# A change to a kernel

A Trainium2 kernel in raw Bass. Each change is traced through the code before it is run; then its result is given, and at the end why.

## The inputs

The reference program's inputs, by name, type and shape:

~~~text
x: float32 [3125, 256]
src: int32 [100000]
dst: int32 [100000]
edge_attr_64: float32 [100000, 64]
edge_type_16: int32 [100000]
edge_weight1: float32 [100000, 1]
L0_gnn_W1: float32 [320, 256]
L0_gnn_b1: float32 [256]
L0_gnn_W2: float32 [256, 256]
L0_gnn_b2: float32 [256]
L0_gnn_Wg: float32 [320, 256]
L0_gnn_bg: float32 [256]
L0_gnn_gamma: float32 [256]
L0_gnn_beta: float32 [256]
L0_mix_W_qk: float32 [2, 256, 256]
L0_mix_b_qk: float32 [2, 256]
L0_mix_W_v: float32 [256, 256]
L0_mix_b_v: float32 [256]
L0_mix_gamma: float32 [256]
L0_mix_beta: float32 [256]
L0_ffn_router_w: float32 [8, 256]
L0_ffn_w1: float32 [8, 256, 256]
L0_ffn_b1: float32 [8, 256]
L0_ffn_w2: float32 [8, 256, 256]
L0_ffn_b2: float32 [8, 256]
L1_gnn_weight: float32 [16, 256, 256]
L1_mix_Wq: float32 [256, 256]
L1_mix_Wkv: float32 [512, 256]
L1_mix_Wproj: float32 [256, 256]
L1_mix_bproj: float32 [256]
L1_ffn_W_gat: float32 [256, 16]
L1_ffn_att_src: float32 [4, 4]
L1_ffn_att_dst: float32 [4, 4]
L1_ffn_b_gat: float32 [16]
L1_ffn_ln_gamma: float32 [16]
L1_ffn_ln_beta: float32 [16]
L1_ffn_W1: float32 [4, 256, 512]
L1_ffn_b1: float32 [4, 512]
L1_ffn_W2: float32 [4, 512, 256]
L1_ffn_b2: float32 [4, 256]
L1_ffn_edge_index: int32 [2, 65536]
~~~

## The kernel

This version passes the check below. Parts that the changes do not touch are left out, as marked.

~~~python
import concourse.bass as bass
from concourse import mybir
from contextlib import ExitStack
F32, F32R, I32 = mybir.dt.float32, mybir.dt.float32r, mybir.dt.int32
ALU, ACT = mybir.AluOpType, mybir.ActivationFunctionType
AX = mybir.AxisListType
NODES, D, EDGES, DE = 3125, 256, 100000, 64
TP = 125
NT = NODES // TP
GROUP = 5
KB = D // 128
HALVES = ((0, 313), (313, 312))
GC = GROUP * TP
ET = 128
SUP = 4
ES = ET * SUP
NSUP = -(-EDGES // ES)
NET = NSUP * SUP
# ... lines 19 to 23 left out
AGGW = 2 * WRAP
# ... lines 25 to 27 left out
GH = 4
# ... lines 29 to 105 left out
def stage_norm(c, tag, groups):
    nc = c.nc
    ctx = ExitStack()
    with ctx:
# ... lines 110 to 122 left out
        who, seen = [], [0, 0]
# ... lines 124 to 165 left out
        with nc.Block() as block:
# ... lines 167 to 190 left out
            def _(dve):
# ... lines 192 to 197 left out
                step(dve.tensor_tensor(c.C[:, :, :], c.X[:, :, :], bc(mean[:, :], 2, D), ALU.subtract))
# ... lines 199 to 253 left out
                                pe.wait_ge(ev[e], t * nev[e] + nev[e] + n)
                            else:
                                e, n = who[max(j for j in range(len(groups)) if j % banks == i % banks)]
                                pe.wait_ge(ev[e], t * nev[e] + n)
                            for b in range(KB):
                                last = pe.matmul(c.ps[1 + i % banks][0:TP, 0:g["n"]], stage_t[:, u, b, :],
                                                 g["w"][:, b, :], start=(b == 0), stop=(b == KB - 1))
                            last.then_inc(prod, 1)
def stage_edges(c, tag, relational):
    nc = c.nc
    ctx = ExitStack()
    W = D if relational else 2 * D
    BODY = 2 * SUP
    NB = NET // BODY
    with ctx:
        def sb(name, shape, dt=F32):
            return c.sb(tag + name, shape, dt, ctx=ctx)
        base_i, base_f = sb("base_i", [128, NSUP], I32), sb("base_f", [128, NSUP])
        src_i, rel = sb("src_i", [128, NET], I32), sb("rel", [128, NET])
        dst_i, neg = sb("dst_i", [128, NET], I32), sb("neg", [128, NET])
        far, far_i, most = sb("far", [1, 1]), sb("far_i", [1, 1], I32), sb("most", [128, 1])
        idx = sb("idx", [128, 2, SUP], I32)
        G = c.big[:, KB * AGGW:KB * AGGW + 2 * SUP * W].rearrange("p (j q w) -> p j q w", j=2, q=SUP)
        near_hot = sb("near_hot", [128, 2, WIN])
        far_hot = c.big[:, KB * AGGW + 2 * SUP * 2 * D + 2 * ES:][:, 0:2 * FAR_WIN].rearrange("p (j n) -> p j n", j=2)
        wide_iota = c.big[:, KB * AGGW + 2 * SUP * 2 * D + 2 * ES + 2 * FAR_WIN:][:, 0:FAR_WIN]
        def window(s, j):
            if s is sems[0]:
                return WIN, near_hot, c.ps[6 + j].rearrange("p (b n) -> p b n", b=KB)[:, :, 0:WIN]
            return FAR_WIN, far_hot, c.psum[:, 6:6 + KB, 0:FAR_WIN]
        loads = [(base_i[:, :], c.i["dst_base"]), (src_i[:, :], c.i["src_t"]), (dst_i[:, :], c.i["dst_t"])]
        if relational:
            type_i, norm = sb("type_i", [128, NET], I32), sb("norm", [128, NET])
            loads += [(type_i[:, :], c.i["type_t"]), (norm[:, :], c.i["norm_t"])]
        else:
            wb_hi, wb_lo = sb("wb_hi", [128, W], F32R), sb("wb_lo", [128, W], F32R)
            w2_hi, w2_lo = sb("w2_hi", [128, KB, D], F32R), sb("w2_lo", [128, KB, D], F32R)
            b2_parts, two = sb("b2_parts", [128, D], F32R), sb("two", [128, 128], F32R)
            parts = sb("attr_parts", [128, 2, ES], F32R)
            attr = c.big[:, KB * AGGW + 2 * SUP * W:][:, 0:2 * ES].rearrange("p (j e) -> p j e", j=2)
            Z, gate = sb("Z", [128, 2, W]), sb("gate", [128, 2, D])
            hT_hi, hT_lo = sb("hT_hi", [128, 2, KB, 128], F32R), sb("hT_lo", [128, 2, KB, 128], F32R)
            msg = sb("msg", [128, 2, D])
            w2_in = Z[:, 0, :].rearrange("p (b n) -> p b n", b=KB)
            loads += [(Z[0:DE, 1, :], c.i["edge_w0"]), (Z[DE:2 * DE, 1, :], c.i["edge_w0"]), (w2_in, blocks(c.i["w2_0"])),
                      (gate[:, 0, :], c.i["b2_0"])]
        loaded, prep, maxed, turned, flag, zeroed, first_done, cut = (
            c.sem(tag + n) for n in ("loaded", "prep", "maxed", "max_turned", "flag", "zeroed", "first_done", "cut"))
        names = ("idx_ready", "G_in0", "G_in1", "hot_ready", "hot_used", "added", "attr_in0",
                 "attr_in1", "attr_rounded", "attr_ready", "z_ready", "zs_ready", "z_turned",
                 "h_rounded", "h_ready", "gate_ready", "core_ready", "msg_ready", "shifted")
        if relational:
            names = ("idx_ready", "G_in0", "G_in1", "hot_ready", "hot_used", "added", "shifted")
        sems = [{n: c.sem(f"{tag}{n}_{j}") for n in names} for j in range(2)]
        begun_adding, begun_gathering = c.sem(tag + "begun_adding"), c.sem(tag + "begun_gathering")
        table = c.table1 if relational else c.table0
        def loop(step):
            def whole(eng):
                for u in range(-3, BODY):
                    step(0, u)
                with eng.Fori(1, NB - 1) as k:
                    for u in range(BODY):
                        step(k, u)
                for u in range(BODY + 3):
                    step(NB - 1, u)
            return whole
        def at(k, u):
            k, u = k + u // BODY, u % BODY
            if isinstance(k, int) and not 0 <= k < NB:
                return None
            return k, u, k * BODY + u, k * 2 + u // SUP, u // SUP, u % SUP
        def sp_pass(sp, s, p):
            if not relational:
                with sp.Fori(0, NSUP // 2) as k:
                    for j in range(2):
                        sp.wait_ge(s["attr_ready"], p * NSUP + k * 2 + j + 1)
                        for half in range(2):
                            c.fence(sp)
                            sp.dma_start(attr[half * DE:(half + 1) * DE, j, :],
                                         c.i["attr_t"][:, bass.ds((k * 2 + j) * ES, ES)]).then_inc(s[f"attr_in{j}"], 16)
# ... lines 334 to 339 stand in the diff
                    else:
                        pool.wait_ge(s["zs_ready"], p * NET + (k * 2 + j) * SUP + SUP)
                    pool.sem_inc(begun_gathering, 1)
                    for q in range(SUP):
                        pool.indirect_dma_start(G[:, j, q, :], None, table,
                                                bass.IndirectOffsetOnAxis(idx[:, j, q:q + 1], 0)).then_inc(
                            s[f"G_in{j}"], 16)
        def pe_pass(pe, s, p):
            def edge_part(a):
                k, u, i, sp_, j, q = a
                if q == 0:
                    pe.wait_ge(s["attr_ready"], p * NSUP + sp_ + 3)
                pe.wait_ge(s["zs_ready"], p * NET + i + 2 * SUP - 1)
                tile = parts[:, j, q * ET:(q + 1) * ET]
                pe.matmul(c.ps[u % 2], tile, wb_hi[:, :], start=True, stop=False)
                pe.matmul(c.ps[u % 2], tile, wb_lo[:, :], start=False, stop=True).then_inc(s["z_ready"], 1)
            def turn(a):
                k, u, i, sp_, j, q = a
                pe.wait_ge(s["zs_ready"], p * NET + i + 2 * SUP + 1)
                pe.wait_ge(s["h_ready"], p * NET + i + 1)
                for b in range(KB):
                    last = pe.transpose(c.ps[2 + u % 2][:, b * 128:(b + 1) * 128], Z[:, u % 2, b * 128:(b + 1) * 128], c.ident[:, :])
                last.then_inc(s["z_turned"], 1)
            def core(a):
                k, u, i, sp_, j, q = a
                pe.wait_ge(s["h_ready"], p * NET + i + 3)
                pe.wait_ge(s["msg_ready"], p * NET + i + 1)
                pe.matmul(c.ps[4 + u % 2][:, 0:D], two[:, :], b2_parts[:, :], start=True, stop=False)
                for b in range(KB):
                    hi, lo = hT_hi[:, u % 2, b, :], hT_lo[:, u % 2, b, :]
                    for x, y in ((hi, w2_hi), (hi, w2_lo), (lo, w2_hi)):
                        last = pe.matmul(c.ps[4 + u % 2][:, 0:D], x, y[:, b, :], start=False, stop=b == KB - 1 and x is lo)
                last.then_inc(s["core_ready"], 1)
            def total(a):
                k, u, i, sp_, j, q = a
                pe.wait_ge(s["hot_ready"], p * NET + i + 1)
                if relational:
                    if q == 0:
                        pe.wait_ge(s[f"G_in{j}"], (p * (NSUP // 2) + k + 1) * 64)
                else:
                    pe.wait_ge(s["msg_ready"], p * NET + i + 3)
                if q == 0:
                    pe.wait_ge(s["added"], p * NSUP + sp_ + (1 if s is sems[0] else 2))
                _, onehot, acc = window(s, j)
                for b in range(KB):
                    lhs = G[:, j, q, b * 128:(b + 1) * 128] if relational else msg[:, u % 2, b * 128:(b + 1) * 128]
                    last = pe.matmul(acc[:, b, :], lhs, onehot[:, u % 2, :], start=q == 0 and (b == 0 or s is sems[1]),
                                     stop=q == SUP - 1, skip_group_check=True)
                last.then_inc(s["hot_used"], 1)
            def step(k, u):
                for ahead, part in ((1, turn), (-1 if relational else -2, total), (0, core), (3, edge_part)):
                    a = at(k, u + ahead)
                    if a and (part is total or not relational):
                        part(a)
            loop(step)(pe)
        def act_pass(act, s, p):
            def step(k, u):
                a = at(k, u + 1)
                if not a:
                    return
                k, u, i, sp_, j, q = a
                act.wait_ge(s["z_turned"], p * NET + i + 3)
                act.wait_ge(s["core_ready"], p * NET + i + 1)
                act.activation(hT_hi[:, u % 2, :, :].rearrange("p b n -> p (b n)"),
                               c.ps[2 + u % 2][:, 0:KB * 128], ACT.Relu).then_inc(s["h_rounded"], 1)
                act.wait_ge(s["zs_ready"], p * NET + i + 2 * SUP + 1)
                act.wait_ge(s["msg_ready"], p * NET + i + 1)
                act.activation(gate[:, u % 2, :], Z[:, u % 2, D:2 * D], ACT.Sigmoid).then_inc(s["gate_ready"], 1)
                if q == SUP - 1 and not (isinstance(k, int) and sp_ + 2 >= NSUP):
                    rounded(sp_ + 2, j, k + 1)
            def rounded(sup, j, k):
                act.wait_ge(s["z_ready"], p * NET + sup * SUP + SUP)
                act.wait_ge(s[f"attr_in{j}"], (p * (NSUP // 2) + k + 1) * 32)
                act.activation(parts[:, j, :], attr[:, j, :], ACT.Copy).then_inc(s["attr_rounded"], 1)
            if not relational:
                rounded(0, 0, 0)
                rounded(1, 1, 0)
                loop(step)(act)
        def dve_pass(dve, s, p):
            def indices(sup, j, uses):
                if relational and not (isinstance(uses, int) and uses == 0):
                    dve.wait_ge(s[f"G_in{j}"], (p * (NSUP // 2) + uses) * 64)
                c.fence(dve)
                dve.tensor_copy(idx[:, j, :], src_i[:, bass.ds(sup * SUP, SUP)]).then_inc(s["idx_ready"], 1)
            def whole_row(a):
                k, u, i, sp_, j, q = a
                dve.wait_ge(s["z_ready"], p * NET + i + 2 * SUP + 1)
                if q == 0:
                    dve.wait_ge(s[f"G_in{j}"], (p * (NSUP // 2) + k + 1) * 64)
                dve.wait_ge(s["z_turned"], p * NET + i + 1)
                dve.wait_ge(s["gate_ready"], p * NET + i + 1)
                dve.tensor_tensor(Z[:, u % 2, :], c.ps[u % 2], G[:, j, q, :], ALU.add).then_inc(s["zs_ready"], 1)
                if q == SUP - 1:
# ... lines 433 to 442 stand in the diff
                dve.wait_ge(s["core_ready"], p * NET + i + 1)
                dve.scalar_tensor_tensor(out=hT_lo[:, u % 2, :, :].rearrange("p b n -> p (b n)"),
                                         in0=c.ps[2 + u % 2][:, 0:KB * 128], scalar=0.0,
                                         in1=hT_hi[:, u % 2, :, :].rearrange("p b n -> p (b n)").bitcast(F32),
                                         op0=ALU.max, op1=ALU.subtract).then_inc(s["h_ready"], 1)
            def hot(a):
                k, u, i, sp_, j, q = a
                dve.wait_ge(s["hot_used"], p * NET + i + 1)
                width, onehot, _ = window(s, j)
                c.fence(dve)
                if relational:
                    dve.tensor_scalar(onehot[:, u % 2, :], wide_iota[:, 0:width], rel[:, bass.ds(i, 1)],
                                      norm[:, bass.ds(i, 1)], ALU.is_equal, ALU.mult).then_inc(s["hot_ready"], 1)
                else:
                    dve.tensor_scalar(onehot[:, u % 2, :], wide_iota[:, 0:width], rel[:, bass.ds(i, 1)], None,
                                      ALU.is_equal).then_inc(s["hot_ready"], 1)
            def message(a):
                k, u, i, sp_, j, q = a
                dve.wait_ge(s["gate_ready"], p * NET + i + 3)
                dve.wait_ge(s["core_ready"], p * NET + i + 3)
                dve.wait_ge(s["hot_used"], p * NET + i + 1)
                dve.tensor_tensor(msg[:, u % 2, :], c.ps[4 + u % 2][:, 0:D], gate[:, u % 2, :], ALU.mult).then_inc(
                    s["msg_ready"], 1)
            def add_window(a):
                k, u, i, sp_, j, q = a
                dve.wait_ge(s["hot_used"], p * NET + i + 3)
                dve.wait_ge(s["added"], p * NSUP + sp_ + 2)
                dve.sem_inc(begun_adding, 1)
                at_node = dve.value_load(base_i[0:1, bass.ds(sp_, 1)], min_val=0, max_val=NODES - 1)
                width, _, acc = window(s, j)
                cols = c.agg[:, :, bass.ds(at_node + (0 if s is sems[0] else WIN + p * FAR_WIN), width)]
                c.fence(dve)
                dve.tensor_tensor(cols, cols, acc, ALU.add).then_inc(s["added"], 1)
            def step(k, u):
                if relational:
                    a = at(k, u)
                    if a:
                        hot(a)
                        if a[5] == 0 and not (isinstance(a[0], int) and a[3] + 1 >= NSUP):
                            indices(a[3] + 1, 1 - a[4], a[0] + a[4])
                else:
                    for ahead, part in ((-1, message), (2, whole_row), (-1, hot), (1, hidden_lo)):
# ... lines 485 to 501 stand in the diff
            eng.wait_ge(flag, 1)
            more = eng.value_load(far_i[0:1, 0:1], min_val=0, max_val=1)
            with eng.If(more > 0):
                eng.wait_ge(first_done, 1)
                with eng.Fori(0, PASSES - 1) as p:
                    one(eng, sems[1], p)
        with nc.Block() as block:
            @block.sync
            def _(sp):
                for dst, src in loads:
                    sp.dma_start(dst, src).then_inc(loaded, 16)
# ... lines 513 to 518 stand in the diff
                for s in sems:
                    dve.sem_inc(s["added"], 2)
                    if not relational:
# ... lines 522 to 528 stand in the diff
                for n in range(FAR_WIN // 128):
                    do(dve.tensor_scalar(wide_iota[:, n * 128:(n + 1) * 128], c.iota[:, :], float(n * 128), None, ALU.add))
                do(dve.tensor_copy(base_f[:, :], base_i[:, :]))
                do(dve.tensor_copy(rel[:, :], dst_i[:, :]))
                rel3 = rel[:, :].rearrange("p (s q) -> p s q", q=SUP)
                do(dve.tensor_tensor(rel3, rel3, bc(base_f[:, :], 2, SUP), ALU.subtract))
                do(dve.tensor_scalar(neg[:, :], rel[:, :], 0.0, float(WRAP), ALU.is_lt, ALU.mult))
                do(dve.tensor_tensor(rel[:, :], rel[:, :], neg[:, :], ALU.add))
                if relational:
                    do(dve.tensor_scalar(neg[:, :], src_i[:, :], float(RELS), None, ALU.mult))
                    do(dve.tensor_tensor(src_i[:, :], neg[:, :], type_i[:, :], ALU.add))
                else:
                    for hi, lo, w in ((wb_hi[:, :], wb_lo[:, :], Z[:, 1, :]), (w2_hi[:, :, :], w2_lo[:, :, :], w2_in)):
                        do(dve.tensor_copy(hi, w))
                        do(dve.tensor_tensor(lo, w, hi.bitcast(F32), ALU.subtract))
                    do(dve.tensor_copy(b2_parts[:, :], gate[:, 0, :]))
                    low = b2_parts[32:64, :]
                    do(dve.tensor_tensor(low, gate[32:64, 0, :], low.bitcast(F32), ALU.subtract))
                    do(dve.memset(two[:, :].bitcast(F32), 0.0))
                    for row in (0, 32):
                        do(dve.memset(two[row:row + 1, :].bitcast(F32), 1.0))
                    dve.sem_inc(cut, 1)
                dve.tensor_reduce(most[:, :], rel[:, :], AX.X, ALU.max).then_inc(maxed, 1)
                dve.wait_ge(turned, 1)
                do(dve.tensor_reduce(far[:, :], c.ps[7][0:1, 0:128], AX.X, ALU.max))
                do(dve.tensor_scalar(far[:, :], far[:, :], float(WIN), None, ALU.is_ge))
                dve.tensor_copy(far_i[:, :], far[:, :]).then_inc(flag, 1)
                dve.wait_ge(zeroed, 1)
                def one(dve, s, p):
                    dve_pass(dve, s, p)
                    dve.wait_ge(s["added"], (p + 1) * NSUP + 2)
                    if s is sems[0]:
                        dve.sem_inc(first_done, 1)
                    dve.tensor_scalar(rel[:, :], rel[:, :], -float(WIN if s is sems[0] else FAR_WIN), None,
                                      ALU.add).then_inc(s["shifted"], 1)
                    dve.wait_ge(s["shifted"], p + 1)
                both(dve, one)
            @block.scalar
            def _(act):
                if not relational:
                    for s in sems:
                        act.sem_inc(s["gate_ready"], 2)
                    act.wait_ge(cut, 1)
                both(act, act_pass)
            @block.tensor
            def _(pe):
                for s in sems:
                    pe.sem_inc(s["hot_used"], 2)
                    if not relational:
                        pe.sem_inc(s["z_ready"], 2 * SUP)
                        pe.sem_inc(s["z_turned"], 2)
                        pe.sem_inc(s["core_ready"], 2)
                pe.wait_ge(maxed, 1)
                pe.transpose(c.ps[7][0:1, 0:128], most[:, :], c.ident[:, :]).then_inc(turned, 1)
                pe.wait_ge(loaded, 16 * len(loads))
                if not relational:
                    pe.wait_ge(cut, 1)
                both(pe, pe_pass)
def stage_context(c, tag, softmax):
    nc = c.nc
    ctx = ExitStack()
    with ctx:
        def sb(name, shape, dt=F32):
            return c.sb(tag + name, shape, dt, ctx=ctx)
        stage = sb("stage", [TP, GROUP, D])
        k_top, top = sb("k_top", [TP, D]), sb("top", [128, KB])
        diag, top_all = sb("diag", [128, KB, 128]), sb("top_all", [TP, D])
        lam, lam_sq = sb("lam", [128, KB, D]), sb("lam_sq", [128, KB, D])
        st = sb("stats", [128, 8, KB])
        gb, wqT, bq = sb("gb", [128, 2, KB]), sb("wqT", [128, KB, D]), sb("bq", [128, KB, TP])
        K, V1 = c.kv[:, :, 0:D], c.kv[:, :, D:2 * D + 1]
        tmp = c.big[0:TP, 12864:12864 + NT * D].rearrange("p (t d) -> p t d", t=NT)
        loaded, do_dve = c.sem(tag + "loaded"), c.sem(tag + "dve_step")
        top_ready, turned, diag_ready, spread = (c.sem(tag + n) for n in ("top", "turned", "diag", "spread"))
        low_ready, exp_ready, k_ready = (c.sem(tag + n) for n in ("low", "exp", "k_ready"))
        staged, unstaged, summed = (c.sem(tag + n) for n in ("staged", "unstaged", "summed"))
        var_ready, std_ready, bn_ready, mixed = (c.sem(tag + n) for n in ("var", "std", "bn", "mixed"))
        with nc.Block() as block:
            @block.sync
            def _(sp):
# ... lines 609 to 614 left out
            def _(dve):
                do = Chain(dve, do_dve)
                do(dve.memset(c.kv[:, :, 2 * D:2 * D + 2], 1.0))
                if softmax:
# ... lines 619 to 627 left out
                    dve.tensor_tensor(K, K, bc(top_all[:, :], 1, NT), ALU.subtract).then_inc(k_ready, 1)
# ... lines 629 to 635 left out
                if softmax:
# ... lines 637 to 642 left out
                    do(dve.tensor_tensor(lam[:, :, :], lam[:, :, :], bc(mean, 2, D), ALU.subtract))
# ... lines 644 to 718 left out
def stage_attend(c, tag):
    nc = c.nc
    ctx = ExitStack()
    N = HALVES[0][1]
    with ctx:
# ... lines 724 to 726 left out
        low, q = sb("low", [128, KB, N]), sb("q", [128, KB, N])
        inv, at = sb("inv", [128, KB, N]), sb("at", [128, KB, N])
        loaded = c.sem(tag + "loaded")
        q_in, low_ready, exp_ready, q_ready, ctx_ready, at_ready, out_ready, added, part = (
            c.sem(tag + n) for n in ("q_in", "low", "exp", "q_ready", "ctx", "at", "out", "added", "part"))
# ... lines 732 to 734 left out
        with nc.Block() as block:
# ... lines 736 to 741 left out
            def _(pe):
# ... lines 743 to 745 left out
                with pe.Fori(0, NT // GROUP) as k:
                    for i, col, n in steps(k):
# ... lines 748 to 761 left out
                        for b in range(KB):
                            for kb in range(KB):
                                last = pe.matmul(c.ps[6 + b][:, 0:n], wp[:, kb, b * 128:(b + 1) * 128], at[:, kb, 0:n],
# ... lines 765 to 767 left out
            def _(act):
                with act.Fori(0, NT // GROUP) as k:
                    for i, col, n in steps(k):
                        act.wait_ge(low_ready, i + 1)
                        act.activation(low[:, :, 0:n], low[:, :, 0:n], ACT.Exp).then_inc(exp_ready, 1)
            @block.vector
            def _(dve):
# ... lines 775 to 779 left out
                with dve.Fori(0, NT // GROUP) as k:
                    for i, col, n in steps(k):
                        dve.wait_ge(q_in, i + 1)
                        dve.tensor_scalar(low[:, :, 0:n], c.psum[:, 0:2, 0:n], 0.0, None, ALU.min).then_inc(low_ready, 1)
                        dve.wait_ge(exp_ready, i + 1)
                        dve.wait_ge(ctx_ready, i + 1)
                        dve.scalar_tensor_tensor(out=q[:, :, 0:n], in0=c.psum[:, 0:2, 0:n], scalar=0.0,
                                                 in1=low[:, :, 0:n], op0=ALU.max, op1=ALU.add).then_inc(q_ready, 1)
# ... lines 788 to 793 left out
                        dve.tensor_tensor(at[:, :, 0:n], c.psum[:, 2:4, 0:n], inv[:, :, 0:n], ALU.mult).then_inc(at_ready, 1)
# ... lines 795 to 801 left out
def stage_sum(c, tag, first):
    nc = c.nc
    ctx = ExitStack()
    with ctx:
# ... lines 806 to 812 left out
        with nc.Block() as block:
# ... lines 814 to 850 left out
            def _(dve):
# ... lines 852 to 867 left out
                if first:
# ... lines 869 to 871 left out
                    do(dve.tensor_tensor(c.C[:, :, :], c.C[:, :, :], bc(mean, 2, D), ALU.subtract))
# ... lines 873 to 903 left out
def stage_route(c, tag):
    nc = c.nc
    ctx = ExitStack()
    with ctx:
# ... lines 908 to 911 left out
        with nc.Block() as block:
# ... lines 913 to 917 left out
            def _(dve):
                do = Chain(dve, steps)
                do(dve.tensor_reduce(total[:, :], L, AX.X, ALU.max))
                dve.tensor_tensor(L, L, bc(total[:, :], 2, E0), ALU.subtract).then_inc(shifted, 1)
# ... lines 922 to 1053 left out
def stage_attention_router(c, tag):
# ... lines 1055 to 1057 left out
    BODY = 2 * SUP
    NB = GSUP // 2
    ROUNDS = 32
    with ctx:
# ... lines 1062 to 1069 left out
        low, high, mid = sb("low", [TP, NT, GH]), sb("high", [TP, NT, GH]), sb("mid", [TP, NT, GH])
# ... lines 1071 to 1075 left out
        S, T = sb("S", [128, 2, SUP, CH]), sb("T", [128, 2, SUP, 2 * GH])
        w, R = sb("w", [128, 2, SUP, GH]), sb("R", [128, 2, SUP, CH])
# ... lines 1078 to 1088 left out
        with nc.Block() as block:
# ... lines 1090 to 1098 left out
            def _(dve):
# ... lines 1100 to 1117 left out
                do(dve.tensor_copy(low[:, :, :], a_src))
# ... lines 1119 to 1140 left out
        def sums(mode, s):
# ... lines 1142 to 1165 left out
            def dve_pass(dve, p):
# ... lines 1167 to 1171 left out
                def logits(k, j):
# ... lines 1173 to 1184 left out
                    dve.tensor_tensor(w[:, j, :, :], w[:, j, :, :], m, ALU.subtract).then_inc(s["e_ready"], 1)
# ... lines 1186 to 1193 left out
                def hots(k, j):
                    for q in range(SUP):
                        i = p * GSUP * SUP + k * BODY + j * SUP + q
                        at = k * BODY + j * SUP + q
# ... lines 1198 to 1202 left out
                        dve.tensor_scalar(row_hot[:, q % 2, :], c.iota[:, 0:TP], hi[:, bass.ds(at, 1)], None,
                                          ALU.is_equal).then_inc(s["hot_ready"], 1)
                        c.fence(dve)
                        dve.scalar_tensor_tensor(out=spread[:, q % 2, :, :], in0=bc(c.iota[:, 0:NT], 2, CH),
                                                 scalar=lo[:, bass.ds(at, 1)], in1=bc(R[:, j, q, :], 1, NT),
# ... lines 1208 to 1246 left out
        with nc.Block() as block:
# ... lines 1248 to 1272 left out
            def _(dve):
                def work(dve):
                    step = c.sem(tag + "g_steps")
                    PER = 10
                    def halve(do):
                        do(dve.tensor_tensor(mid[:, :, :], high[:, :, :], low[:, :, :], ALU.subtract))
                        do(dve.scalar_tensor_tensor(out=mid[:, :, :], in0=mid[:, :, :], scalar=0.5, in1=low[:, :, :],
# ... lines 1280 to 1286 left out
                    with dve.Fori(0, ROUNDS) as p:
# ... lines 1288 to 1292 left out
                        do(dve.tensor_tensor(y4[:, :, :], mid[:, :, :], low[:, :, :], ALU.subtract))
                        do(dve.tensor_tensor(y4[:, :, :], y4[:, :, :], x4[:, :, :], ALU.mult))
                        do(dve.tensor_tensor(low[:, :, :], low[:, :, :], y4[:, :, :], ALU.add))
                        do(dve.tensor_scalar(x4[:, :, :], x4[:, :, :], -1.0, 1.0, ALU.mult, ALU.add))
                        do(dve.tensor_tensor(y4[:, :, :], mid[:, :, :], high[:, :, :], ALU.subtract))
# ... lines 1298 to 1314 left out
        with nc.Block() as block:
# ... lines 1316 to 1340 left out
            def _(dve):
# ... lines 1342 to 1346 left out
                dve.tensor_tensor(own[:, :, :], y4[:, :, :], m_dst, ALU.subtract).then_inc(own_in, 1)
# ... lines 1348 to 1360 left out
                do(dve.tensor_tensor(agg[:, :, :], agg[:, :, :], bc(mean, 2, 16), ALU.subtract))
# ... lines 1362 to 1373 left out
                dve.tensor_tensor(second, second, first, ALU.subtract).then_inc(e_in, 1)
# ... lines 1375 to 1434 left out
def prepare(i):
# ... lines 1436 to 1451 left out
    attr = np.zeros((DE, NET * ET), np.float32)
    attr[:, :EDGES] = i["edge_attr_64"].T
    a["attr_t"] = attr
# ... lines 1455 to 1492 left out
~~~

## The check

Each version is built for the chip and then run in the instruction-level simulator with its race detector on. The run must end, and the outputs must be finite and agree with the reference within bounds. A version can fail by a data race, a semaphore race, a deadlock, NaN or inf, wrong values, a read of memory that it has not written, or a refusal by the build. The simulator fills memory that was never written with NaN and refuses most reads of bytes that still belong to an earlier tile.

## Change 1, to the kernel above

~~~diff
--- before.py
+++ after.py
@@ -334,6 +334,12 @@
         def pool_pass(pool, s, p):
             with pool.Fori(0, NSUP // 2) as k:
                 for j in range(2):
+                    if not relational:
+                        pool.wait_ge(s["attr_rounded"], p * NSUP + k * 2 + j + 1)
+                        low = parts[DE:2 * DE, j, :]
+                        pool.tensor_tensor(low, attr[DE:2 * DE, j, :], low.bitcast(F32), ALU.subtract).then_inc(
+                            s["attr_ready"], 1)
+                        pool.wait_ge(s["attr_ready"], p * NSUP + k * 2 + j + 3)
                     pool.wait_ge(s["idx_ready"], p * NSUP + k * 2 + j + 1)
                     if relational:
                         pool.wait_ge(s["added"], p * NSUP + k * 2 + j + 1)
@@ -433,10 +439,6 @@
                     nxt = at(k, u + BODY)
                     if nxt and not (isinstance(k, int) and sp_ + 2 >= NSUP):
                         indices(sp_ + 2, j, k + 1)
-            def attr_lo(sup, j):
-                dve.wait_ge(s["attr_rounded"], p * NSUP + sup + 1)
-                dve.tensor_tensor(parts[DE:2 * DE, j, :], attr[DE:2 * DE, j, :], parts[DE:2 * DE, j, :].bitcast(F32),
-                                  ALU.subtract).then_inc(s["attr_ready"], 1)
             def hidden_lo(a):
                 k, u, i, sp_, j, q = a
                 dve.wait_ge(s["h_rounded"], p * NET + i + 1)
@@ -485,17 +487,12 @@
                         a = at(k, u + ahead)
                         if a:
                             part(a)
-                    a = at(k, u + 1)
-                    if a and a[5] == SUP - 1 and not (isinstance(a[0], int) and a[3] + 2 >= NSUP):
-                        attr_lo(a[3] + 2, a[4])
                 a = at(k, u - (2 if relational else 3))
                 if a and a[5] == SUP - 1:
                     add_window(a)
             indices(0, 0, 0)
             if not relational:
                 indices(1, 1, 0)
-                attr_lo(0, 0)
-                attr_lo(1, 1)
             loop(step)(dve)
         def both(eng, one):
             one(eng, sems[0], 0)
@@ -513,6 +510,9 @@
                 both(sp, sp_pass)
             @block.gpsimd
             def _(pool):
+                if not relational:
+                    for s in sems:
+                        pool.sem_inc(s["attr_ready"], 2)
                 both(pool, pool_pass)
             @block.vector
             def _(dve):
@@ -522,7 +522,6 @@
                         dve.sem_inc(s["zs_ready"], 2 * SUP)
                         dve.sem_inc(s["msg_ready"], 2)
                         dve.sem_inc(s["h_ready"], 2)
-                        dve.sem_inc(s["attr_ready"], 2)
                 dve.memset(c.agg, 0.0).then_inc(zeroed, 1)
                 dve.wait_ge(loaded, 16 * len(loads))
                 do = Chain(dve, prep)
~~~

### Trace

1. The hunks in order.
- `pool_pass`, non-relational branch: adds a wait on `attr_rounded`, a Pool `tensor_tensor` on `parts[64:128, j, :]` and `attr[64:128, j, :]`, an increment of `attr_ready`, and a wait on it.
- `dve_pass`: `attr_lo` is deleted.
- `step` and the prologue on DVE: the per-super call `attr_lo(a[3] + 2, a[4])` and the calls for supers 0 and 1 are deleted.
- Pool block: seeds `attr_ready` by 2 for both semaphore sets.
- DVE block: the same seed is deleted.

No shape or bank changes and nothing is allocated.

2. Constants. `NSUP = -(-100000 // 512)` is 196, `NET` is 784, `BODY` is 8 and `NB` is 98. The Pool loop runs 98 trips of two, so 196 subtractions per pass. The removed code ran supers 0 and 1, then `a[3] + 2` for every super whose successor exists, also 196. Totals of `attr_ready` per pass are unchanged: 2 + 196.

3. Is the operand legal on Pool? Both inputs and the output are SBUF (`attr` is a slice of `c.big`, `parts` comes from `sb`), and the Trainium skill bars GpSimd only from PSUM. Shapes are all [64, 512]. All start at partition 64, so each Q7 core reads and writes its own partitions. Output dtype F32R with `low.bitcast(F32)` as input are the dtypes the DVE instruction had. The skill does not say whether GpSimd writes F32R; it names no exclusion either. This remains a small residual doubt. `parts` and `attr` exist only when not relational, and the branch is guarded by `if not relational`.

4. Who writes the bytes before Pool reads? For super 0, SP passes `attr_ready >= 1` on the seed of 2 and issues two DMAs, raising `attr_in0` to 32. ACT `rounded(0, 0, 0)` waits `z_ready >= 4` (seed 8) and `attr_in0 >= 32`, then writes all of `parts[:, 0, :]` and raises `attr_rounded` to 1. Pool waits `attr_rounded >= 1`. Both `attr` and the high part therefore precede the read, transitively through ACT. For super 100, j = 0, k = 50: ACT waits `attr_in0 >= 51 * 32` and Pool waits `attr_rounded >= 101`. The order is the same.

5. Can SP overwrite `attr` while Pool reads it? SP for super 2 waits `attr_ready >= 3`, which is the seed plus the completion of Pool's subtraction for super 0. For super n the value n + 1 means supers 0 to n - 2 are done, the last of which used the same j. Pool's subtraction also came after ACT's read of that buffer. Closed by `sp.wait_ge(s["attr_ready"], p * NSUP + k * 2 + j + 1)`.

6. Can PE read `parts` early, or ACT overwrite it early? `edge_part` at q = 0 waits `attr_ready >= sp_ + 3`, exactly the completion for `sp_`. ACT's `rounded(sup)` waits `z_ready >= sup * 4 + 4`, with seed 8, so all edge matmuls of super sup - 2 are complete, and these came after Pool's write. No pair is left open.

7. Semaphore race on `attr_ready`? All increments, seed included, now come from Pool. At most one subtraction is in flight, because Pool then waits for `k * 2 + j + 3`: 3 for super 0, 4 for super 1, 198 for super 195. A value can be reached by one set of increments only. If Pool seeds late, SP waits at 1; no wait needs the seed from DVE. Moving the seed also drops no ordering: DVE issued it before its first memset, and so it covered no DVE work.

8. Which orders did the removed DVE waits supply to others? DVE's wait on `attr_rounded` also told it about ACT's sigmoid and Relu. The places that need this have their own waits. `whole_row` waits `z_turned >= i + 1` and `gate_ready >= i + 1` (seed 2), so both readers of `Z` for tile i - 2 are done. `hidden_lo` waits `h_rounded >= i + 1` and `core_ready >= i + 1`. `message` waits `gate_ready >= i + 3`. On PE, the old `attr_ready` carried DVE progress; `edge_part` still has `zs_ready >= i + 7`, which with seed 8 means tile i - 2 was read from `c.ps[u % 2]`. `turn` has `h_ready >= i + 1` and `core` has `msg_ready >= i + 1`. Banks stay ordered.

9. Deadlock at the start? Pool waits for ACT's `rounded(0)`, which needs `cut`, SP's loads and seeds only. Pool raises `attr_ready` to 3, so `edge_part(0)` goes. Pool then waits `idx_ready >= 1` from DVE's `indices(0, 0, 0)`, which stands before DVE's loop, and `zs_ready >= 4`, seeded. It gathers, then does super 1: `rounded(1, 1, 0)` is also ahead of ACT's loop. `edge_part` of tile 4 waits for 4 and gets it.

10. Deadlock in the middle? The coupling is new: the subtraction for super n stands behind the gather for n - 1. That gather needs `zs_ready >= 4(n - 1) + 4`, with seed 8, so rows through tile 4n - 9. PE's `edge_part` for tile 4n is in the step of tile 4n - 3, after PE has issued `turn(4n - 2)` and `core(4n - 3)`. The gather's `indices(n - 1)` follows `whole_row(4n - 9)`. The round for n is issued by ACT after tile 4n - 5; that needs its transpose, `core` of 4n - 7, its row and `message` of 4n - 7, all from PE steps before the blocked one.
For n = 2: the gather for super 1 uses seeds, `rounded(2)` follows tile 3, and PE blocks for tile 8 in the step of tile 5, with turns through 6 and cores through 5 issued.
In the other direction, the gather for n now waits on `rounded(n)`, after ACT's tile 4n - 5. The first reader of that gather is `whole_row(4n)`, later still, and nothing for tile 4n - 5 needs it. No cycle forms.

11. Last trip and further passes. At super 195 Pool waits `attr_rounded >= 196`; ACT issues it when a tile of super 193 has q = 3, and skips only `sp_ + 2 >= 196`. On the far set, Pool uses separate semaphores already seeded by 2, and enters after `first_done`. For p = 1, super 0, SP waits `attr_ready >= 197`, meaning super 194 of p = 0 is done; ACT waits `z_ready >= 788`, the edges of super 194; Pool waits `attr_rounded >= 197`. Buffers and counts carry over.

12. Do the neighbours on Pool matter? The subtraction and the following gathers share no bytes, since `G` ends where `attr` starts for `W` = 512. The skill says Pool and a two-input DVE operation contend for a port and that one blocks; that costs time, not order. Values are the same fp32 difference, rounded to the same output type.

13. Weighing. No race, cycle or missing count was found. The riskiest new access is Pool's in-place write of `parts[64:128]`; `pool.wait_ge(s["attr_rounded"], ...)` orders it after ACT, and PE's `attr_ready >= sp_ + 3` before the matmuls. The remaining doubt is the F32R output on Pool. The forecast is a pass.

Verdict before the run: it passes the check (chance of passing: 87 in 100).

### Result

The version failed with a data race.

~~~text
RaceCondition: Serialization hazard (Pool instruction with Q7 core 4 reading SBUF partitions 64-79 then Pool instruction with Q7 core 0 reading SBUF partitions 64-79): the earlier instruction completes at semaphore $145 >= 64 and engine Pool has only waited for $145 >= 0 when the current instruction issues; two Q7 cores both reading, or both writing, the same 16 SBUF partitions at the same time can corrupt data and hang the Pool engine (seen on trn2 hardware). Make the Pool engine wait for the earlier instruction's completion before it issues the current one.
Earlier instruction:
I-919 :  PL DMACopy out=[dt.float32@big_set+14080:[[21504, 128], [1, 512]]] in=[dt.float32@table0_set:[[512, 3125], [1, 512]], dt.int32@e0_idx_set+3:[[8, 128], [1, 1]], R[Pool_last_index_917]] queue=qPoolDynamic mode=Copy oob_is_err=True cce_op=AluOpType.bypass single_packet=False ant_dge_precooked=False  update:S[e0_G_in0_0]+=16
Current instruction:
I-923 :  PL TensorTensor wait:S[e0_attr_rounded_0]>=R[Pool_tmp_920] out=[dt.float32r@e0_attr_parts_set+66048:[[1024, 64], [1, 512]]] in=[dt.float32@big_set+1393408:[[21504, 64], [1, 512]], dt.float32@e0_attr_parts_set+66048:[[1024, 64], [1, 512]]] op=AluOpType.subtract  update:S[e0_attr_ready_0]++1
~~~

## Trying a fix

I-919 is the q = 3 gather of super 0: `idx` offset 3, and output offset 14080 = `KB * AGGW` (12544) + 3 * 512. Its update takes `G_in0` to 64. I-923 is the added subtraction of super 1: the first input's column is 1393408 - 64 * 21504 = 17152 = 16640 + 512, so j = 1. Pool reaches it after waits on `attr_rounded` only. A compute instruction that starts at partition 64 gives partitions 64-79 to core 0, while the gather's read there belongs to core 4; step 3's claim that each core keeps its own partitions is false. The added `pool.tensor_tensor` set this off. The repair must make Pool wait for each super's four gathers before the next subtraction. A wait after the `q` loop covers both `j`, the back edge and a change of pass. The opposite order is already covered by the added `attr_ready` wait.

~~~diff
--- before.py
+++ after.py
@@ -351,4 +351,6 @@
                                                 bass.IndirectOffsetOnAxis(idx[:, j, q:q + 1], 0)).then_inc(
                             s[f"G_in{j}"], 16)
+                    if not relational:
+                        pool.wait_ge(s[f"G_in{j}"], (p * (NSUP // 2) + k + 1) * 64)
         def pe_pass(pe, s, p):
             def edge_part(a):
~~~

Four gathers add 64 to `G_in{j}` per trip, so the wait reads 64 after super 0 and 98 * 64 after the last trip of pass 0, matching DVE's count in `whole_row`. Only issued gathers raise it, so no cycle over another engine is added. Both orders of gather and subtraction are then held by a direct Pool wait. What remains is the F32R output on Pool, or a race later in the run that this one hid; both look less likely than a pass. Chance of passing: 85 in 100.

The patched version passed the check.

The pass confirms the added Pool wait on `G_in{j}`, the last super and the F32R output in the simulator; the patched version was not run on a chip. It cures the fault and keeps the subtraction on Pool, giving up the overlap of a super's gathers with the next subtraction. The wait could also stand directly before `pool.tensor_tensor`, with the `j` and the count of the super before. Between I-919 and I-923 Pool waits on `attr_rounded` only; its waits on `attr_ready`, `idx_ready` and `zs_ready` for super 0 stand before I-919, so they cannot cover that gather.

## Why change 1 failed

The rule comes from the message: two Q7 cores must not both read, or both write, the same 16 SBUF partitions at once. Before the change `pool_pass` held only gathers that read `idx` from partition 0, so each block of partitions fell to the same core in all of them. A chip could be harmed: the message says that the overlap can corrupt data and hang the Pool engine, as seen on trn2 hardware.

The trace in hindsight. Step 3 went wrong: "All start at partition 64, so each Q7 core reads and writes its own partitions." Within the one instruction the operands do agree, since they share a start. The step did not ask how a start at 64 shifts the cores, and never compared that with the gather before it.

Step 12 looked at that neighbour but asked only whether "the subtraction and the following gathers share no bytes". The gather before the subtraction matters, and the hazard is by partition, not byte. The printed code shows it: gathers on `idx[:, j, q:q + 1]`, then `low = parts[DE:2 * DE, j, :]`, with no wait on `G_in` in `pool_pass`. Step 13 carries the gap into the verdict: it finds no race and names the write of `parts[64:128]` as the riskiest access, while the open pair was the subtraction and the gathers issued before it.

The semaphore counts in steps 2, 5 to 7, 10 and 11 hold on recount. The patched version keeps those waits and ran to its end, so the check met no deadlock with the added wait in place, and the doubt over the F32R output did not come true there.

To carry over. When work is added to Pool, work out which Q7 core reads and which writes each block of 16 partitions in each instruction. Where two instructions have different cores read, or different cores write, the same block, look for a wait by which Pool knows that the earlier instruction has completed before it issues the later one, even if no bytes are shared.
